# Routed phase: four output staging buffers instead of two, with a separate wait before the pair numbers are reloaded

A Trainium2 kernel in raw Bass, reviewed for correctness before it was run.

## The reference

~~~python
import numpy as np
import jax
import jax.numpy as jnp
def _softmax(x, axis=-1):
    return jax.nn.softmax(x, axis=axis)
def _gelu(x):
    return jax.nn.gelu(x, approximate=True)
def _silu(x):
    return jax.nn.silu(x)
def _sigmoid(x):
    return jax.nn.sigmoid(x)
def _layernorm(x, axis=-1, eps=1e-05):
    m = jnp.mean(x, axis=axis, keepdims=True)
    v = jnp.var(x, axis=axis, keepdims=True)
    return (x - m) / jnp.sqrt(v + eps)
def _scatter_add(tgt, idx, src, axis=0):
    return tgt.at[idx].add(src)
def _segment_sum(src, seg, n):
    return jax.ops.segment_sum(src, seg, n)
kernel_name = 'mk_adj_ffn_d1_adj_r2_8495fe'
def setup_inputs(seed: int=0):
    np.random.seed(seed)
    _w = jnp.asarray
    def _rec_inputs():
        import jax
        import jax.numpy as jnp
        _gk = jax.random.key(seed)
        x = -0.000929 + 1 * jax.random.normal(jax.random.fold_in(_gk, 1), (128, 128, 128), jnp.float32)
        _w = (1.0 + jnp.arange(128, dtype=jnp.float32)) ** (-0.5)
        _w = _w / _w.mean()
        _pij = jnp.clip(0.0625 * _w[:, None] * _w[None, :], 0.0, 1.0)
        _a = jax.random.uniform(jax.random.fold_in(_gk, 2), (128, 128, 128)) < _pij
        _a = jnp.logical_or(_a, jnp.eye(128, dtype=bool))
        _af = _a.astype(jnp.float32)
        adj = _af
        return (x, adj)
    x, adj = _rec_inputs()
    def _L0_gnn_setup():
        import jax, jax.numpy as jnp
        import numpy as np
        B, N = (1, 2048)
        D_IN, D_OUT, H = (128, 128, 8)
        HD = D_OUT // H
        NEG = -9000000000000000.0
        def _xavier(key, shape):
            lim = np.sqrt(6.0 / (shape[0] + shape[1])).astype(np.float32)
            return jax.random.uniform(key, shape, jnp.float32, -lim, lim)
        key = jax.random.key(seed)
        ks = jax.random.split(key, 8)
        x = jax.random.normal(ks[0], (B, N, D_IN), jnp.float32)
        adj = (jax.random.uniform(ks[1], (B, N, N)) < 0.05).astype(jnp.float32)
        idx = jnp.arange(N)
        adj = adj.at[:, idx, idx].set(1.0)
        Wq = _xavier(ks[2], (D_IN, D_OUT))
        bq = jnp.zeros((D_OUT,), jnp.float32)
        Wk = _xavier(ks[3], (D_IN, D_OUT))
        bk = jnp.zeros((D_OUT,), jnp.float32)
        Wv = _xavier(ks[4], (D_IN, D_OUT))
        bv = jnp.zeros((D_OUT,), jnp.float32)
        Wo = _xavier(ks[5], (D_OUT, D_OUT))
        bo = jnp.zeros((D_OUT,), jnp.float32)
        return dict(x=x, adj=adj, Wq=Wq, bq=bq, Wk=Wk, bk=bk, Wv=Wv, bv=bv, Wo=Wo, bo=bo)
    _L0_gnn_all = _L0_gnn_setup()
    _L0_gnn_in = {k: v for k, v in _L0_gnn_all.items() if k in ('Wq', 'bq', 'Wk', 'bk', 'Wv', 'bv', 'Wo', 'bo')}
    del _L0_gnn_all
    def _L0_ffn_setup():
        import jax, jax.numpy as jnp
        import numpy as np
        B, S, D, F, E, K = (8, 1024, 128, 512, 8, 2)
        key = jax.random.key(seed)
        ks = jax.random.split(key, 10)
        s = 0.02
        return {'x': jax.random.normal(ks[0], (B, S, D), dtype=jnp.float32), 'Wr': jax.random.normal(ks[1], (D, E), dtype=jnp.float32) * s, 'W1s': jax.random.normal(ks[2], (D, F), dtype=jnp.float32) * s, 'b1s': jnp.zeros((F,), dtype=jnp.float32), 'W2s': jax.random.normal(ks[3], (F, D), dtype=jnp.float32) * s, 'b2s': jnp.zeros((D,), dtype=jnp.float32), 'W1p': jax.random.normal(ks[4], (E, D, F), dtype=jnp.float32) * s, 'b1p': jnp.zeros((E, F), dtype=jnp.float32), 'W2p': jax.random.normal(ks[5], (E, F, D), dtype=jnp.float32) * s, 'b2p': jnp.zeros((E, D), dtype=jnp.float32)}
    _L0_ffn_all = _L0_ffn_setup()
    _L0_ffn_in = {k: v for k, v in _L0_ffn_all.items() if k in ('Wr', 'W1s', 'b1s', 'W2s', 'b2s', 'W1p', 'b1p', 'W2p', 'b2p')}
    del _L0_ffn_all
    return {'x': x, 'adj': adj, 'L0_gnn_Wq': _L0_gnn_in['Wq'], 'L0_gnn_bq': _L0_gnn_in['bq'], 'L0_gnn_Wk': _L0_gnn_in['Wk'], 'L0_gnn_bk': _L0_gnn_in['bk'], 'L0_gnn_Wv': _L0_gnn_in['Wv'], 'L0_gnn_bv': _L0_gnn_in['bv'], 'L0_gnn_Wo': _L0_gnn_in['Wo'], 'L0_gnn_bo': _L0_gnn_in['bo'], 'L0_ffn_Wr': _L0_ffn_in['Wr'], 'L0_ffn_W1s': _L0_ffn_in['W1s'], 'L0_ffn_b1s': _L0_ffn_in['b1s'], 'L0_ffn_W2s': _L0_ffn_in['W2s'], 'L0_ffn_b2s': _L0_ffn_in['b2s'], 'L0_ffn_W1p': _L0_ffn_in['W1p'], 'L0_ffn_b1p': _L0_ffn_in['b1p'], 'L0_ffn_W2p': _L0_ffn_in['W2p'], 'L0_ffn_b2p': _L0_ffn_in['b2p']}
def reference(x, adj, L0_gnn_Wq, L0_gnn_bq, L0_gnn_Wk, L0_gnn_bk, L0_gnn_Wv, L0_gnn_bv, L0_gnn_Wo, L0_gnn_bo, L0_ffn_Wr, L0_ffn_W1s, L0_ffn_b1s, L0_ffn_W2s, L0_ffn_b2s, L0_ffn_W1p, L0_ffn_b1p, L0_ffn_W2p, L0_ffn_b2p):
    import jax
    import jax.numpy as jnp
    def _L0_gnn_ref(x, adj, Wq, bq, Wk, bk, Wv, bv, Wo, bo):
        import jax, jax.numpy as jnp
        import numpy as np
        B, N = (1, 2048)
        D_IN, D_OUT, H = (128, 128, 8)
        HD = D_OUT // H
        NEG = -9000000000000000.0
        def _xavier(key, shape):
            lim = np.sqrt(6.0 / (shape[0] + shape[1])).astype(np.float32)
            return jax.random.uniform(key, shape, jnp.float32, -lim, lim)
        b, n, _ = x.shape
        def split_heads(t):
            return t.reshape(b, n, H, HD).transpose(0, 2, 1, 3)
        q = split_heads(x @ Wq + bq)
        k = split_heads(x @ Wk + bk)
        v = split_heads(x @ Wv + bv)
        scores = jnp.einsum('bhqd,bhkd->bhqk', q, k) / np.float32(np.sqrt(HD))
        scores = jnp.where(adj[:, None, :, :] > 0, scores, jnp.float32(NEG))
        attn = jax.nn.softmax(scores, axis=-1)
        out = jnp.einsum('bhqk,bhkd->bhqd', attn, v)
        out = out.transpose(0, 2, 1, 3).reshape(b, n, D_OUT)
        return out @ Wo + bo
    def _L0_ffn_ref(x, Wr, W1s, b1s, W2s, b2s, W1p, b1p, W2p, b2p):
        import jax, jax.numpy as jnp
        import numpy as np
        B, S, D, F, E, K = (8, 1024, 128, 512, 8, 2)
        gelu = lambda t: jax.nn.gelu(t, approximate=False)
        shared = gelu(x @ W1s + b1s) @ W2s + b2s
        rw = jax.nn.softmax(x @ Wr, axis=-1)
        topw, topi = jax.lax.top_k(rw, K)
        topw = topw / jnp.sum(topw, axis=-1, keepdims=True)
        mask = jnp.sum(jax.nn.one_hot(topi, E, dtype=topw.dtype) * topw[..., None], axis=-2)
        h = gelu(jnp.einsum('bsd,edf->bsef', x, W1p) + b1p)
        priv = jnp.einsum('bsef,efd->bsed', h, W2p) + b2p
        routed = jnp.einsum('bsed,bse->bsd', priv, mask)
        return shared + routed
    x = x + _L0_gnn_ref(_layernorm(x, axis=-1), adj, L0_gnn_Wq, L0_gnn_bq, L0_gnn_Wk, L0_gnn_bk, L0_gnn_Wv, L0_gnn_bv, L0_gnn_Wo, L0_gnn_bo)
    x = x + _L0_ffn_ref(_layernorm(x, axis=-1), L0_ffn_Wr, L0_ffn_W1s, L0_ffn_b1s, L0_ffn_W2s, L0_ffn_b2s, L0_ffn_W1p, L0_ffn_b1p, L0_ffn_W2p, L0_ffn_b2p)
    return x
_drawn_inputs = setup_inputs
def setup_inputs(seed=0):
    import zlib
    import numpy as np
    out = dict(_drawn_inputs(seed))
    spreads = {'L0_gnn_bq': (0.0, 0.1),
     'L0_gnn_bk': (0.0, 0.8),
     'L0_gnn_bv': (0.0, 0.1),
     'L0_gnn_bo': (0.0, 0.1),
     'L0_ffn_b1s': (0.0, 0.386),
     'L0_ffn_b2s': (0.0, 0.1),
     'L0_ffn_b1p': (0.0, 0.521),
     'L0_ffn_b2p': (0.0, 0.1)}
    factors = {}
    for name, (base, spread) in spreads.items():
        noise = np.random.default_rng([zlib.crc32(name.encode()), seed]).standard_normal(out[name].shape)
        drawn = base * np.exp(spread * noise) if base else spread * noise
        out[name] = jnp.asarray(drawn.astype(out[name].dtype))
    for name, factor in factors.items():
        out[name] = (out[name] * factor).astype(out[name].dtype)
    return out
~~~

## The kernel before

This version passed the check below.

Parts that the change does not touch are left out, as marked.

~~~python
from contextlib import ExitStack
import concourse.bass as bass
from concourse import mybir
ALU = mybir.AluOpType
ACT = mybir.ActivationFunctionType
AX_X = mybir.AxisListType.X
F32 = mybir.dt.float32
U32 = mybir.dt.uint32
I32 = mybir.dt.int32
F16 = mybir.dt.float16
BF16 = mybir.dt.bfloat16
P = 128
NT = 128
GT = 4
NG = NT // GT
H = 8
HD = 16
VW = 2 * HD
HH = H // 2
NEG = -9000000000000000.0
EPS = 1e-5
E = 8
EA = E + 1
FC = 4
F = FC * P
TOP = 2
SHARED = E
UT = GT * P
WHOLE = TOP * NT * P // UT - E
HALF = UT // 2
NU = WHOLE + (TOP * NT * P - WHOLE * UT) // HALF + E
ROW = P + 2
REGION = NT * P + UT
assert REGION % P == 0 and (E - 1) * REGION // P + NT <= 2048
BLANK = E * REGION
SENT = NG - 3
KEPT = NG
LATE = 2
NIN = 8
ASKED = 1
SCALE_COLS = (NT + 1) * E
XS = 64.0
WS = 64.0
HS = 16.0
def attention_phase(nc, ctx, d, x_res, x_rows, row_words, logits, rt, row_sent, xT_dram, slots_dram):
    def sb(name, shape, dt=F32):
        return ctx.enter_context(nc.sbuf_tensor(name, shape, dt))
    def ps(name, shape, dt=F32):
        return ctx.enter_context(nc.psum_tensor(name, shape, dt))
    def sem(name):
        return ctx.enter_context(nc.semaphore(name))
# ... lines 52 to 74 left out
    QT = sb("QT", [P, 2, GT * P])
    KT = sb("KT", [P, 2, 2, GT * P])
    V = sb("V", [P, 2, GT, H, VW])
# ... lines 78 to 97 left out
    S = ps("S", [P, 4, 512])
    PT = ps("PT", [P, HH, P])
    OD = ps("OD", [P, 512])
    ON = ps("ON", [P, 512])
    M0 = ps("M0", [P, 512])
    S_heads = S[:, :, 0:2 * P].rearrange("p r (e k) -> p r e k", e=2)
    RANK = ON[:, H * VW:H * VW + GT * E].rearrange("p (j e) -> p j e", e=E)
# ... lines 105 to 116 left out
    def wait(eng, name, count):
        if not (isinstance(count, int) and count <= 0):
            eng.wait_ge(s[name], count)
    def set_up(eng, g):
        if not isinstance(g, int):
            eng.wait_ge(prep, 4)
    LAST_ROWS = {NG - 2: xnT, NG - 1: QT[:, 1]}
# ... lines 124 to 127 left out
    def has(g, off=0, n=NG):
        return not isinstance(g, int) or 0 <= g - off < n
    M0_ORDER = [("aT", 2, "aT_sb"), ("out", 2, "x2_done"), ("xT", -1, "xT_sb"),
                ("Q", -1, "q_sb"), ("K", -1, "k_sb"), ("V", -1, "v_sb"), ("lg", 3, "lg_sb")]
    LAST = {(NG - 2, "aT"): S[:, 0], (NG - 2, "out"): S[:, 1], (NG - 1, "aT"): S[:, 2], (NG - 1, "out"): S[:, 3]}
    def last_bank(g, task):
        return LAST.get((g, task), M0) if isinstance(g, int) else M0
    def m0_free(pe, task, g):
        at = [t[0] for t in M0_ORDER].index(task)
# ... lines 137 to 150 left out
    def rows_turned(eng, g):
        if isinstance(g, int) and g in last_turned:
            eng.wait_ge(last_turned[g], GT * 16)
        else:
            wait(eng, "x2T_in", (g + 1) * GT * 16)
    NCONST = 13
# ... lines 157 to 160 left out
    def _(sp):
# ... lines 162 to 169 left out
        def load_x(g, q):
            if not isinstance(g, int) or g >= 2:
                sp.wait_ge(x_loaded[q], g // 2 * 16 if isinstance(g, int) else (g - q) * 8)
            sp.dma_start(x_res[:, bass.ds(g * GT, GT), :],
                         d["x"][bass.ds(g * GT, GT)].rearrange("b t c -> t b c")).then_inc(x_loaded[q], 16)
# ... lines 175 to 185 left out
        def turn_rows(g, q):
            done = last_turned[g] if isinstance(g, int) and g in last_turned else s["x2T_in"]
            for j in range(GT):
                sp.dma_start_transpose(xT[:, q, :, j * P:(j + 1) * P], rows16(g)[:, j].rearrange("p a c -> p (a c)"))\
                    .then_inc(done, 16)
        load_x(0, 0)
        load_adj(0, 0)
# ... lines 193 to 220 left out
        for g in range(NG - 6, NG - 2):
            if g + 1 == NG - 2:
                keep_rows(g + 1)
                store_xT(g, g % 2)
                turn_rows(g + 1, (g + 1) % 2)
            else:
                store_xT(g, g % 2)
                keep_rows(g + 1)
# ... lines 229 to 248 left out
    def _(pool):
# ... lines 250 to 276 left out
        def split(g):
# ... lines 278 to 288 left out
            set_up(pool, g)
            rows = rows16(g)
            if g in LAST_ROWS:
                wait(pool, "v_ps", NG)
                wait(pool, "s_ps", NT)
            else:
                wait(pool, "x2T_in", g * GT * 16)
                wait(pool, "rows_kept", 16 * g)
# ... lines 297 to 299 left out
            wait(pool, "xs2_done", g + 1)
            pool.tensor_copy(rows[:, :, 0], xc2[:]).then_inc(s["hi_done"], 1)
            wait(pool, "hi_done", g + 1)
            pool.tensor_tensor(rows[:, :, 1], xc2[:], rows[:, :, 0], ALU.subtract).then_inc(s["split_done"], 1)
        def mask(g, q):
            pool.wait_ge(adj_loaded[q], (g // 2 + 1) * 16)
            wait(pool, "s_ps", (g - 1) * GT)
            pool.tensor_scalar(negmask[:, q], adj[:, q], 0.0, NEG, ALU.is_le, ALU.mult).then_inc(s["mask_ready"], 1)
        def scatter(g, j, paced=None):
            if paced is not None and paced < NT:
                wait(pool, "s_ps", paced + 1)
            wait(pool, "slot_ready", g + 1)
            wait(pool, "rows_kept", 16 * (g + 1))
            if g:
                pool.wait_ge(row_sent[j], 16 * g)
            pool.indirect_dma_start(slots_dram, bass.IndirectOffsetOnAxis(ap=rt.pair_slot[:, g * GT + j, 0:1], axis=0),
                                    row_words[:, g * GT + j, :], None).then_inc(row_sent[j], 16)
        mask(0, 0)
# ... lines 318 to 341 left out
    def _(dve):
# ... lines 343 to 366 left out
        def stats1(g, q):
            set_up(dve, g)
            dve.wait_ge(x_loaded[q], (g // 2 + 1) * 16 if isinstance(g, int) else (g - q) * 8 + 16)
            wait(dve, "xn_ready", g - 1)
            wait(dve, "aggr1", g)
# ... lines 372 to 374 left out
        def gather1(g, q):
            wait(dve, "bn1_done", g + 1)
            if not isinstance(g, int):
                dve.memset(turn[:], 0.0)
            for j in range(GT):
# ... lines 380 to 452 left out
        def step(g, q):
# ... lines 454 to 460 left out
            for j in range(GT):
# ... lines 462 to 466 left out
                if j == 3 and has(g, 4):
                    place(g - 4, q, min(t - 2, NT) if isinstance(t, int) else t - 2)
                if has(t, 3, NT):
                    normalise(t - 3, g if j == 3 else g - 1, q if j == 3 else 1 - q, (j - 3) % GT)
                if j == 2 and has(g, -1):
                    keep_K(g + 1, 1 - q)
# ... lines 473 to 564 left out
    def _(pe):
# ... lines 566 to 568 left out
        def m0_task(task, g, q, step_g):
# ... lines 570 to 575 left out
            elif task in "QK":
                m0_free(pe, task, step_g)
                mm = pe.matmul(M0[:, :], (wq if task == "Q" else wk)[:], xnT[:], start=True, stop=True)
                mm.then_inc(s["q_ps" if task == "Q" else "k_ps"], 1)
            elif task == "V":
                m0_free(pe, task, step_g)
# ... lines 582 to 585 left out
            elif task == "aT":
                wait(pe, "norm_done", (g + 1) * GT)
                bank = last_bank(g, task)
                if bank is not M0:
                    wait(pe, "sub_done", NT)
                else:
                    m0_free(pe, task, step_g)
                for j in range(GT):
                    mm = pe.transpose(bank[:, j * P:(j + 1) * P], attn[:, q, j].rearrange("p h c -> p (h c)"), ident[:])
                mm.then_inc(s["aT_ps"], 1)
            elif task == "out":
                wait(pe, "aT_sb", g + 1)
                bank = last_bank(g, task)
                if bank is M0:
                    m0_free(pe, task, step_g)
                for j in range(GT):
                    mm = pe.matmul(bank[:, j * P:(j + 1) * P], attnT[:, j * P:(j + 1) * P], wo[:], start=True, stop=True)
                mm.then_inc(s["out_ps"], 1)
            elif task == "lg":
                rows_turned(pe, g)
                if isinstance(g, int) and g >= NG - 3:
                    wait(pe, "lg_sb", g)
                else:
                    m0_free(pe, task, step_g)
                for j in range(GT):
# ... lines 611 to 624 left out
        def step(g, q):
            for j in range(GT):
# ... lines 627 to 630 left out
                if has(t, 0, NT):
# ... lines 632 to 636 left out
                    for r in range(4):
                        rows = slice(32 * r, 32 * r + 32)
                        pe.matmul(S_heads[:, r], QT[rows, q, j * P:(j + 1) * P], KT[rows, q, :, j * P:(j + 1) * P],
                                  start=True, stop=False)
                    for r in range(4):
# ... lines 642 to 644 left out
                if j == 3 and has(g, 4):
                    rank(g - 4, q, min(t - 3, NT) if isinstance(t, int) else t - 3)
                if tasks[0] and has(tasks[0][1]):
                    m0_task(*tasks[0], g)
# ... lines 649 to 667 left out
                if has(t, 2, NT):
                    vq, vj = (q, j - 2) if j >= 2 else (1 - q, j + 2)
                    if vj == 0:
                        wait(pe, "v_sb", g + 1)
# ... lines 672 to 680 left out
        def turn_probs(half):
            if half == 0:
                wait(pe, "exp_done", NT)
                wait(pe, "pt_sb", 2 * (NT - 1))
            else:
                wait(pe, "pt_sb", 2 * (NT - 1) + 1)
            for h in range(HH):
# ... lines 688 to 721 left out
def router_phase(nc, ctx, d, f, rt, logits, row_words, row_sent, xT_dram, slots_dram):
    def sb(name, shape, dt=F32):
        return ctx.enter_context(nc.sbuf_tensor(name, shape, dt))
    def sem(name):
        return ctx.enter_context(nc.semaphore(name))
    CH = 8
    CT = NT // CH
# ... lines 729 to 733 left out
    NB = EA * FC
    bias_rows = sb("bias_rows", [NB, P])
    R = f.Y[:, :].rearrange("p b j c -> p b (j c)")
# ... lines 737 to 775 left out
    def _(pool):
        for g in range(SENT, KEPT):
# ... lines 778 to 781 left out
            for j in range(GT):
                pool.wait_ge(row_sent[j], 16 * g)
                pool.indirect_dma_start(slots_dram, bass.IndirectOffsetOnAxis(ap=rt.pair_slot[:, g * GT + j, 0:1], axis=0),
                                        row_words[:, g * GT + j, :], None).then_inc(row_sent[j], 16)
        for j in range(GT):
# ... lines 787 to 791 left out
    def _(pe):
# ... lines 793 to 806 left out
        for c in range(CH):
            for b in range(2):
                first, end = max(c * CT, b * NT // 2), (b + 1) * NT // 2
                if first < end:
                    pe.matmul(R_tiles[:, first:end], counts[:, c], rt.later[:, (first - c * CT) * E:(end - c * CT) * E],
                              start=False, stop=c == (CH if b else CH // 2) - 1)
        pe.matmul(totals, rt.ones[:], counts1, start=True, stop=False)
        for c in range(CH):
# ... lines 815 to 822 left out
            dve.wait_ge(routed, steps[0])
        def wide(v):
            return v.unsqueeze(2).to_broadcast([P, NT, E])
        def over_tiles(v):
            return v.unsqueeze(1).to_broadcast([P, NT, E])
        keys = over_tiles(rt.keys[:])
        then(dve.tensor_reduce(m2[:], logits[:], AX_X, ALU.max))
        dve.tensor_tensor(diff[:], m2[:], rt.top1[:], ALU.subtract).then_inc(diff_ready, 1)
        then(dve.tensor_tensor(eq, logits[:], wide(m2[:]), ALU.is_equal))
        then(dve.tensor_tensor(eq, eq, keys, ALU.mult))
        then(dve.tensor_reduce(key[:], eq, AX_X, ALU.max))
        dve.tensor_tensor(pick2, wide(key[:]), keys, ALU.is_equal).then_inc(pick2_ready, 1)
        dve.wait_ge(counts_ps, 1)
        dve.tensor_copy(counts, chunk_counts.unsqueeze(2).to_broadcast([P, CH, P])).then_inc(counts_sb, 1)
        dve.wait_ge(ranks_ps, 1)
        then(dve.tensor_tensor(eq, R_tiles, pick2, ALU.mult))
        with nc.allow_low_precision(reason="whole numbers below 2 ** 24"):
            then(dve.tensor_reduce(rt.pair_slot[:, :, 1], eq, AX_X, ALU.add))
        then(dve.tensor_copy(rt.tot[:], totals))
        dve.wait_ge(b2_loaded, 16)
class Ffn:
    def __init__(self, nc, ctx, logits):
        def ps(name, shape, dt=F32):
            return ctx.enter_context(nc.psum_tensor(name, shape, dt))
        def sb(name, shape, dt=F32):
            return ctx.enter_context(nc.sbuf_tensor(name, shape, dt))
        self.w1 = sb("w1", [P, 2, EA, F], F16)
        self.w2 = sb("w2", [P, 2, EA, FC, P], F16)
        self.biases = sb("biases", [P, EA, FC])
        self.b2 = logits[:, :, :].rearrange("p t e -> p (t e)").rearrange("p (e c) -> p e c", c=P)
        self.b2s = sb("b2s_rows", [P, P])
        self.scaled_by_act = FC - 1
        self.hid = sb("hid", [P, FC, F])
        self.Z = ps("Z", [P, FC, UT])
        self.Y = ps("Y", [P, 2, GT, P])
        self.B6 = ps("B6", [P, 512])
        self.B7 = ps("B7", [P, 512])
        self.h16 = sb("h16", [P, 2, 2, FC, F], F16)
        self.pieces = [self.h16[:, b] for b in range(2)]
        self.xT = sb("xTu", [P, 2, 2, UT], F16)
        self.ident = sb("ident_f", [P, P])
    def semaphores(self, nc, ctx, kind):
        def sem(name):
            return ctx.enter_context(nc.semaphore(f"{name}_{kind}"))
        self.xT_ready = [sem("xT_ready0"), sem("xT_ready1")]
        self.z_ps, self.gelu_done, self.hi_done, self.lo_done = sem("z_ps"), sem("gelu"), sem("hhi"), sem("hlo")
        self.y_ps, self.y_read = sem("y_ps"), sem("y_read")
        self.scaled = sem("scaled")
    def places_for_rows(self, nc, ctx, x_rows):
        spare = x_rows[:, :, :].rearrange("p t c -> p (t c)")
        at = NIN * 2 * UT
        self.rows_in = spare[:, 0:at].rearrange("p (n a t) -> p n a t", n=NIN, a=2)
        self.pair_of = [spare[:, at + n * 2 * GT:at + (n + 1) * 2 * GT].bitcast(U32) for n in range(NIN)]
        self.turned = [ctx.enter_context(nc.semaphore(f"rows_turned{n}")) for n in range(NIN)]
        self.numbers_in = [ctx.enter_context(nc.semaphore(f"numbers_in{n}")) for n in range(NIN)]
    def ask_for_rows(self, sp, unit_start, slots_dram, u, n, w):
        row = sp.value_load(unit_start[0:1, bass.ds(u, 1)], min_val=0, max_val=BLANK)
        sp.dma_start_transpose(self.rows_in[:, n, :, 0:w], slots_dram.bitcast(F16)[bass.ds(row, w), 0:2 * P])\
            .then_inc(self.turned[n], 16)
        sp.dma_start(self.pair_of[n][:, 0:w // P].unsqueeze(2),
                     slots_dram[bass.ds(row, w), P:P + 1].rearrange("(j p) o -> p j o", p=P),
                     allow_slow_non_contiguous=True).then_inc(self.numbers_in[n], 16)
    def piece(self, b):
        return self.pieces[b % len(self.pieces)]
    def bank(self, b, c):
        if b % 2 and c >= FC - 2:
            return (self.B6, self.B7)[c - (FC - 2)]
        return self.Z[:, c]
    def hidden(self, pe, u, e, b, w=UT):
        for c in range(FC):
            back = 2 if c >= FC - 2 else 1
            if not (isinstance(u, int) and u < back):
                pe.wait_ge(self.gelu_done, u * FC + (c + 1 - back * FC))
            for n, (k, m) in enumerate(((0, 0), (0, 1), (1, 0))):
                mm = pe.matmul(self.bank(b, c)[:, 0:w], self.w1[:, k, :, c * P:(c + 1) * P][:, e, :], self.xT[:, b, m, 0:w],
                               start=n == 0, stop=n == 2)
            mm.then_inc(self.z_ps, 1)
    def output(self, pe, u, e, b, w=UT):
        pe.wait_ge(self.lo_done, u * FC + FC)
        if not (isinstance(u, int) and u < 2):
            pe.wait_ge(self.y_read, u - 1)
        for j in range(w // P):
            for c in range(FC):
                for n, (k, m) in enumerate(((0, 0), (0, 1), (1, 0))):
                    mm = pe.matmul(self.Y[:, b % 2, j], self.piece(b)[:, k, c, j * P:(j + 1) * P], self.w2[:, m, :, c][:, e, :],
                                   start=c == 0 and n == 0, stop=c == FC - 1 and n == 2)
        mm.then_inc(self.y_ps, 1)
    def activate(self, act, u, bias, b, w=UT):
        def hi(c):
            act.wait_ge(self.gelu_done, u * FC + c + 1)
            if c == 0 and not (isinstance(u, int) and u < len(self.pieces)):
                act.wait_ge(self.y_ps, u + 1 - len(self.pieces))
            act.activation(self.piece(b)[:, 0, c, 0:w], self.hid[:, c, 0:w], ACT.Copy, scale=HS).then_inc(self.hi_done, 1)
        for c in range(FC):
            act.wait_ge(self.z_ps, u * FC + c + 1)
            if not (isinstance(u, int) and u == 0):
                act.wait_ge(self.lo_done, u * FC + (c + 1 - FC))
            if 0 < c <= self.scaled_by_act:
                hi(c - 1)
            act.activation(self.hid[:, c, 0:w], self.bank(b, c)[:, 0:w], ACT.Gelu, bias=bias[:, c:c + 1],
                           scale=1.0 / (XS * WS)).then_inc(self.gelu_done, 1)
        if self.scaled_by_act == FC:
            hi(FC - 1)
    def lows(self, dve, u, b, w=UT):
        for c in range(FC):
            if c < self.scaled_by_act:
                dve.wait_ge(self.hi_done, u * self.scaled_by_act + c + 1)
            else:
                dve.wait_ge(self.gelu_done, u * FC + c + 1)
                dve.tensor_scalar(self.piece(b)[:, 0, c, 0:w], self.hid[:, c, 0:w], HS, None, ALU.mult).then_inc(self.scaled, 1)
                dve.wait_ge(self.scaled, u * (FC - self.scaled_by_act) + c - self.scaled_by_act + 1)
            dve.scalar_tensor_tensor(out=self.piece(b)[:, 1, c, 0:w], in0=self.hid[:, c, 0:w], scalar=HS,
                                     in1=self.piece(b)[:, 0, c, 0:w], op0=ALU.mult, op1=ALU.subtract).then_inc(self.lo_done, 1)
def shared_phase(nc, ctx, d, f, rt, x_res, pair_weight, x_rows, row_words, row_sent, xT_dram, slots_dram):
    def sb(name, shape, dt=F32):
        return ctx.enter_context(nc.sbuf_tensor(name, shape, dt))
    def sem(name):
        return ctx.enter_context(nc.semaphore(name))
    NW = TOP * E
    NS = 4
# ... lines 943 to 946 left out
    FREED = 7
    STAGE = 12
# ... lines 949 to 970 left out
    U = NG
    w_src = [d["W1p"][e] for e in range(E)] + [d["W2p"][e].rearrange("(c p) d -> p c d", p=P) for e in range(E)]
    def w_parts(n):
        return [f.w1[:, k, n] if n < E else f.w2[:, k, n - E].rearrange("p c d -> p (c d)") for k in range(2)]
    def rows_gone(eng):
        for j in range(GT):
            eng.wait_ge(row_sent[j], 16 * (NG + FREED))
    @block.sync
    def _(sp):
# ... lines 980 to 982 left out
        def stage_weight(n):
            if n >= NS:
                sp.wait_ge(w_split, n - NS + 1)
            st = stage[:, n % NS]
            sp.dma_start(st if n < E else st.rearrange("p (c d) -> p c d", c=FC), w_src[n]).then_inc(w_staged[n % NS], 16)
        def blank_rows(at):
            sp.dma_start(slots_dram[bass.ds(at, UT), :].rearrange("(p j) c -> p j c", p=P),
                         blank[:].unsqueeze(1).to_broadcast([P, GT, ROW])).then_inc(blanked, 16)
        staged = 0
# ... lines 992 to 1013 left out
        for u in range(ASKED):
            f.ask_for_rows(sp, rt.unit_start, slots_dram, u, u, UT)
    @block.gpsimd
    def _(pool):
        pool.memset(blank[:, 0:P], 0)
        pool.memset(blank[:, P + 1:ROW], 0).then_inc(blank_ready, 1)
        def scatter(t, k):
            j = t % GT
            pool.wait_ge(row_sent[j], 16 * (k * NG + t // GT))
            pool.indirect_dma_start(slots_dram, bass.IndirectOffsetOnAxis(ap=rt.pair_slot[:, t, k:k + 1], axis=0),
                                    row_words[:, t, :], None).then_inc(row_sent[j], 16)
        for u in range(NG):
# ... lines 1026 to 1032 left out
    def _(pe):
        def unit(u, b):
            pe.wait_ge(f.xT_ready[b], u * 8 + 16 if b == 0 else u * 8 + 8)
            f.hidden(pe, u, SHARED, b)
            if not (isinstance(u, int) and u < 1):
                f.output(pe, u - 1, SHARED, 1 - b)
        unit(0, 0)
# ... lines 1040 to 1056 left out
    def _(dve):
# ... lines 1058 to 1081 left out
        def whole_units_of_experts():
            then(dve.tensor_scalar(upto[:], upto[:], float(WHOLE), None, ALU.min))
            then(dve.memset(whole[:, E:E + 1], 0.0))
            then(dve.tensor_copy(whole[:, 0:1], upto[:, 0:1]))
            then(dve.tensor_tensor(whole[:, 1:E], upto[:, 1:E], upto[:, 0:E - 1], ALU.subtract))
            then(dve.tensor_scalar(stride[:], whole[:, 0:E], -float(UT), float(REGION), ALU.mult, ALU.add))
        def rows_left_over():
            then(dve.scalar_tensor_tensor(out=need[:], in0=whole[:, 0:E], scalar=-float(UT), in1=count[:],
                                          op0=ALU.mult, op1=ALU.add))
            then(dve.tensor_scalar(need[:], need[:], float(HALF - 1), None, ALU.add))
            then(dve.tensor_copy(need_i[:], need[:]))
            then(dve.tensor_scalar(need_i[:], need_i[:], HALF.bit_length() - 1, None, ALU.logical_shift_right))
            then(dve.tensor_copy(need[:], need_i[:]))
            then(dve.tensor_scalar(last[:, 0:1], need[:, 0:1], float(WHOLE), None, ALU.add))
        def running_half_units(some):
            for e in some:
                then(dve.tensor_tensor(last[:, e:e + 1], last[:, e - 1:e], need[:, e:e + 1], ALU.add))
        def strides_of_half_units():
            then(dve.tensor_tensor(half_stride[:], whole[:, 1:E + 1], whole[:, 0:E], ALU.subtract))
            then(dve.tensor_scalar(half_stride[:], half_stride[:], float(UT), float(REGION), ALU.mult, ALU.add))
            then(dve.scalar_tensor_tensor(out=half_stride[:], in0=need[:], scalar=-float(HALF), in1=half_stride[:],
                                          op0=ALU.mult, op1=ALU.add))
            then(dve.tensor_scalar(first[:, 0:1], whole[:, 0:1], float(UT), -float(WHOLE * HALF), ALU.mult, ALU.add))
        def table_of_units():
            dve.wait_ge(c_loaded, 32)
            for units, ends, strides in ((slice(0, WHOLE), upto, stride), (slice(WHOLE, NU), last, half_stride)):
                n = units.stop - units.start
                then(dve.tensor_tensor(passed[:, units], ends[0:1].unsqueeze(1).to_broadcast([1, n, E]),
                                       unit_ids[:, units].unsqueeze(2).to_broadcast([1, n, E]), ALU.is_le))
                then(dve.tensor_tensor(terms[:, units], passed[:, units], strides[0:1].unsqueeze(1).to_broadcast([1, n, E]),
                                       ALU.mult))
        def experts_of_units():
            then(dve.tensor_reduce(expert_f[:], passed, AX_X, ALU.add))
            then(dve.tensor_reduce(start_f[:], terms, AX_X, ALU.add))
            then(dve.tensor_scalar(expert_f[:], expert_f[:], float(E - 1), None, ALU.min))
            then(dve.tensor_copy(rt.unit_expert[:], expert_f[:]))
        def starts_of_units():
            then(dve.tensor_scalar(start_f[:, WHOLE:NU], start_f[:, WHOLE:NU], first[0:1, 0:1], None, ALU.add))
            for units, rows in ((slice(0, WHOLE), UT), (slice(WHOLE, NU), HALF)):
                then(dve.scalar_tensor_tensor(out=start_f[:, units], in0=unit_ids[:, units], scalar=float(rows),
                                              in1=start_f[:, units], op0=ALU.mult, op1=ALU.add))
            then(dve.tensor_scalar(start_f[:], start_f[:], float(BLANK), None, ALU.min))
            dve.tensor_copy(rt.unit_start[:], start_f[:]).then_inc(units_listed, 1)
        def split_weight(n):
            hi, lo = w_parts(n)
            dve.wait_ge(w_staged[n % NS], 16 * (n // NS + 1))
            dve.tensor_scalar(hi, stage[:, n % NS], WS, None, ALU.mult).then_inc(w_hi, 1)
            dve.wait_ge(w_hi, n + 1)
            dve.scalar_tensor_tensor(out=lo, in0=stage[:, n % NS], scalar=WS, in1=hi,
                                     op0=ALU.mult, op1=ALU.subtract).then_inc(w_split, 1)
        dve.wait_ge(b2_in, 16)
        dve.tensor_tensor(f.b2, f.b2, f.b2s[:].unsqueeze(1).to_broadcast([P, E, P]), ALU.add).then_inc(b2_added, 1)
        split = 0
        for u in range(U):
            f.lows(dve, u, u % 2)
            if u >= 1:
                add(u - 1, 1 - u % 2)
            if u == 3:
                weights_of_pairs()
            if u == 4:
                units_of_experts()
            if u == 5:
                running_whole_units(range(1, E))
            if u == 6:
                whole_units_of_experts()
            if u == 7:
                rows_left_over()
            if u == 8:
                running_half_units(range(1, E))
            if u == 9:
                strides_of_half_units()
            if u == STAGE:
                rows_gone(dve)
                table_of_units()
            if u == STAGE + 1:
                experts_of_units()
            if u == STAGE + 2:
                starts_of_units()
            if u > STAGE and split < NW:
                split_weight(split)
                split += 1
        add(U - 1, 1)
def routed_phase(nc, ctx, d, f, x_rows, unit_expert, unit_start, slots_dram, pairs_dram):
    def sem(name):
        return ctx.enter_context(nc.semaphore(name))
    f.semaphores(nc, ctx, "r")
    spare = x_rows[:, :, :].rearrange("p t c -> p (t c)")
    NY = 2
    LEAD = 6
    f.xT, pair_of, turned, numbers_in = f.rows_in, f.pair_of, f.turned, f.numbers_in
    at = NIN * 2 * (UT + GT)
    y_sb = [spare[:, at + n * 2 * UT:at + (n + 1) * 2 * UT].bitcast(F32).rearrange("p (j c) -> p j c", c=P)
            for n in range(NY)]
    at += NY * 2 * UT
    f.pieces = f.pieces + [spare[:, at + n * 2 * FC * UT:at + (n + 1) * 2 * FC * UT].rearrange("p (k c t) -> p k c t", k=2, c=FC)
                           for n in range(2)]
    f.scaled_by_act = FC - 2
    sent = [sem(f"y_sent{n}") for n in range(NY)]
    block = ctx.enter_context(nc.Block())
    U = NU
    def whole_units(eng, unit):
        for u in range(NIN):
            unit(u, u, UT, UT)
        with eng.Fori(1, WHOLE // NIN) as r:
            for n in range(NIN):
                unit(NIN * r + n, n, UT, UT)
    def octets(eng, unit):
        whole_units(eng, unit)
        for n in range(NIN):
            unit(WHOLE + n, n, HALF, HALF if n >= LATE else UT)
        with eng.Fori(WHOLE // NIN + 1, NU // NIN) as r:
            for n in range(NIN):
                unit(NIN * r + n, n, HALF, HALF)
    def turns(u, n, buffers):
        return (u - n) * (16 // buffers)
    def early(u, n=0):
        return isinstance(u, int) and u < n
    @block.sync
    def _(sp):
        def load(u, n, w, w1):
            if not early(u, LEAD):
                sp.wait_ge(f.y_read, u + 1 - LEAD)
            if not early(u, ASKED):
                f.ask_for_rows(sp, unit_start, slots_dram, u, n, w)
        octets(sp, load)
    @block.gpsimd
    def _(pool):
        def send(u, n, w):
            pool.wait_ge(f.y_read, u + 1)
            pool.wait_ge(numbers_in[n], turns(u, n, NIN) + 16)
            for j in range(w // P):
                if j == 2 and u + LATE + 1 < U:
                    pool.wait_ge(f.z_ps, (u + LATE + 1) * FC + 3)
                pool.indirect_dma_start(
                    pairs_dram,
                    bass.IndirectOffsetOnAxis(ap=pair_of[n][:, j:j + 1], axis=0),
                    y_sb[n % NY][:, j], None,
                    bounds_check=TOP * NT * P - 1, oob_is_err=False).then_inc(sent[n % NY], 16)
        for u in range(NU):
            send(u, u % NIN, UT if u < WHOLE else HALF)
        for n in range(NY):
            pool.wait_ge(sent[n], 16 * (WHOLE * GT + (NU - WHOLE) * HALF // P) // NY)
    @block.tensor
    def _(pe):
        def expert(u):
            return pe.value_load(unit_expert[0:1, bass.ds(u, 1)], min_val=0, max_val=E - 1)
        chosen = [None] * NIN
        def unit(u, n, w, w1):
            pe.wait_ge(turned[n], turns(u, n, NIN) + 16)
            chosen[n] = expert(u)
            f.hidden(pe, u, chosen[n], n, w)
            if not early(u, LATE):
                e = chosen[(n - LATE) % NIN] if n >= LATE or isinstance(u, int) and u >= WHOLE + LATE else expert(u - LATE)
                f.output(pe, u - LATE, e, (n - LATE) % NIN, w1)
        whole_units(pe, unit)
        for u in range(WHOLE, U):
            unit(u, u % NIN, HALF, HALF if u >= WHOLE + LATE else UT)
        for u in range(U - LATE, U):
            f.output(pe, u, chosen[u % NIN], u % NIN, HALF)
    @block.scalar
    def _(act):
        def unit(u, n, w, w1):
            e = act.value_load(unit_expert[0:1, bass.ds(u, 1)], min_val=0, max_val=E - 1)
            f.activate(act, u, f.biases[:, e], n, w)
        octets(act, unit)
    @block.vector
    def _(dve):
        def sends_before(u, n, w):
            if w == UT:
                return turns(u, n, NY) * GT
            return turns(WHOLE, 0, NY) * GT + (turns(u, n, NY) - turns(WHOLE, 0, NY)) * (HALF // P)
        def keep_y(u, n, w):
            e = dve.value_load(unit_expert[0:1, bass.ds(u, 1)], min_val=0, max_val=E - 1)
            dve.wait_ge(f.y_ps, u + 1)
            if not early(u, NY):
                dve.wait_ge(sent[n % NY], sends_before(u, n % NY, w))
            dve.scalar_tensor_tensor(out=y_sb[n % NY][:, 0:w // P], in0=f.Y[:, n % 2, 0:w // P], scalar=1.0 / (HS * WS),
                                     in1=f.b2[:, bass.ds(e, 1)].to_broadcast([P, w // P, P]),
                                     op0=ALU.mult, op1=ALU.add).then_inc(f.y_read, 1)
        def unit(u, n, w, w1):
            f.lows(dve, u, n, w)
            if not early(u, LATE):
                keep_y(u - LATE, (n - LATE) % NIN, w1)
        octets(dve, unit)
        for u in range(U - LATE, U):
            keep_y(u, u % NIN, HALF)
def combine_phase(nc, ctx, x_res, pair_weight, pairs_dram, out):
    def sem(name):
        return ctx.enter_context(nc.semaphore(name))
    CT = 8
    NB = 3
    y = ctx.enter_context(nc.sbuf_tensor("y_pairs", [P, NB, TOP, CT, P], F32))
    loaded = [sem(f"pairs_in{n}") for n in range(NB)]
    first_added, both_added, stored = sem("first_added"), sem("both_added"), sem("stored")
    block = ctx.enter_context(nc.Block())
    steps = NT // CT
    pairs = pairs_dram[0:TOP * NT * P, :].rearrange("(k p t) c -> p k t c", k=TOP, p=P)
    @block.sync
    def _(sp):
        for i in range(steps):
            if i >= NB:
                sp.wait_ge(both_added, i - NB + 1)
            for k in range(TOP):
                sp.dma_start(y[:, i % NB, k], pairs[:, k, i * CT:(i + 1) * CT, :]).then_inc(loaded[i % NB], 16)
    @block.scalar
    def _(act):
        for i in range(steps):
            act.wait_ge(both_added, i + 1)
            act.dma_start(out[i * CT:(i + 1) * CT].rearrange("b t c -> t b c"),
                          x_res[:, i * CT:(i + 1) * CT, :]).then_inc(stored, 16)
        act.wait_ge(stored, 16 * steps)
    @block.vector
    def _(dve):
        for i in range(steps):
            dve.wait_ge(loaded[i % NB], 16 * TOP * (i // NB + 1))
            for k in range(TOP):
                if k:
                    dve.wait_ge(first_added, i + 1)
                for t in range(CT):
                    xt = x_res[:, i * CT + t, :]
                    ins = dve.scalar_tensor_tensor(out=xt, in0=y[:, i % NB, k, t],
                                                   scalar=pair_weight[:, i * CT + t, k:k + 1], in1=xt,
                                                   op0=ALU.mult, op1=ALU.add)
                ins.then_inc(both_added if k else first_added, 1)
class Routing:
    def __init__(self, nc, ctx):
        def sb(name, shape, dt=F32):
            return ctx.enter_context(nc.sbuf_tensor(name, shape, dt))
# ... lines 1310 to 1319 left out
        self.unit_expert = sb("unit_expert", [1, NU], I32)
        self.unit_start = sb("unit_start", [1, NU], I32)
def build(nc, d, out):
    xT_dram = nc.dram_tensor("xT_dram", (NG, P, 2, UT), F16).ap()
    slots_dram = nc.dram_tensor("slots_dram", (BLANK + UT, ROW), U32).ap()
    pairs_dram = nc.dram_tensor("pairs_dram", (TOP * NT * P, P), F32).ap()
    with ExitStack() as whole:
        def sb(name, shape, dt=F32, ctx=whole):
            return ctx.enter_context(nc.sbuf_tensor(name, shape, dt))
        x_res = sb("x_res", [P, NT, P])
        pair_weight = sb("pair_weight", [P, NT, TOP])
        with ExitStack() as mid:
# ... lines 1332 to 1335 left out
            row_sent = [mid.enter_context(nc.semaphore(f"row_sent{i}")) for i in range(GT)]
            with ExitStack() as ctx:
                attention_phase(nc, ctx, d, x_res, x_rows, row_words, logits, rt, row_sent, xT_dram, slots_dram)
            f = Ffn(nc, mid, logits)
            f.semaphores(nc, mid, "s")
            f.places_for_rows(nc, mid, x_rows)
            with ExitStack() as ctx:
                router_phase(nc, ctx, d, f, rt, logits, row_words, row_sent, xT_dram, slots_dram)
            with ExitStack() as ctx:
                shared_phase(nc, ctx, d, f, rt, x_res, pair_weight, x_rows, row_words, row_sent, xT_dram, slots_dram)
            with ExitStack() as ctx:
                routed_phase(nc, ctx, d, f, x_rows, rt.unit_expert, rt.unit_start, slots_dram, pairs_dram)
        with ExitStack() as ctx:
            combine_phase(nc, ctx, x_res, pair_weight, pairs_dram, out)
_INS = ["x", "adj"] + ["L0_gnn_" + n for n in ("Wq", "bq", "Wk", "bk", "Wv", "bv", "Wo", "bo")] + \
       ["L0_ffn_" + n for n in ("Wr", "W1s", "b1s", "W2s", "b2s", "W1p", "b1p", "W2p", "b2p")]
def kernel(**inputs):
# ... lines 1353 to 1369 left out
    for name, a in arrays.items():
        fed[f"in_{name}_dram"] = a
        d[name.split("_")[-1] if name in _INS else name] = nc.dram_tensor(
            f"in_{name}_dram", a.shape, _mybir.dt.from_np(a.dtype), kind="ExternalInput").ap()
    out = nc.dram_tensor("out_0_dram", (NT, P, P), _mybir.dt.float32, kind="ExternalOutput").ap()
# ... lines 1375 to 1378 left out
~~~

## The change

The routed experts' outputs are staged in SBUF and scattered to `pairs_dram`. Going from two staging buffers to four lets the vector engine run further ahead of the scatters. With four buffers, the old chain through `y_read` no longer shows that a unit's scatters have finished reading `pair_of[n]` when the unit eight later reloads it. `ask_for_rows` therefore takes an optional wait, placed between the row transpose and the load of the numbers, and `sends_before` is generalised to count the sends for either reuse distance.

~~~diff
--- before.py
+++ after.py
@@ -874,12 +874,14 @@
         self.rows_in = spare[:, 0:at].rearrange("p (n a t) -> p n a t", n=NIN, a=2)
         self.pair_of = [spare[:, at + n * 2 * GT:at + (n + 1) * 2 * GT].bitcast(U32) for n in range(NIN)]
         self.turned = [ctx.enter_context(nc.semaphore(f"rows_turned{n}")) for n in range(NIN)]
         self.numbers_in = [ctx.enter_context(nc.semaphore(f"numbers_in{n}")) for n in range(NIN)]
-    def ask_for_rows(self, sp, unit_start, slots_dram, u, n, w):
+    def ask_for_rows(self, sp, unit_start, slots_dram, u, n, w, after=None):
         row = sp.value_load(unit_start[0:1, bass.ds(u, 1)], min_val=0, max_val=BLANK)
         sp.dma_start_transpose(self.rows_in[:, n, :, 0:w], slots_dram.bitcast(F16)[bass.ds(row, w), 0:2 * P])\
             .then_inc(self.turned[n], 16)
+        if after is not None:
+            sp.wait_ge(*after)
         sp.dma_start(self.pair_of[n][:, 0:w // P].unsqueeze(2),
                      slots_dram[bass.ds(row, w), P:P + 1].rearrange("(j p) o -> p j o", p=P),
                      allow_slow_non_contiguous=True).then_inc(self.numbers_in[n], 16)
     def piece(self, b):
@@ -1165,9 +1167,9 @@
     def sem(name):
         return ctx.enter_context(nc.semaphore(name))
     f.semaphores(nc, ctx, "r")
     spare = x_rows[:, :, :].rearrange("p t c -> p (t c)")
-    NY = 2
+    NY = 4
     LEAD = 6
     f.xT, pair_of, turned, numbers_in = f.rows_in, f.pair_of, f.turned, f.numbers_in
     at = NIN * 2 * (UT + GT)
     y_sb = [spare[:, at + n * 2 * UT:at + (n + 1) * 2 * UT].bitcast(F32).rearrange("p (j c) -> p j c", c=P)
@@ -1193,17 +1195,25 @@
             for n in range(NIN):
                 unit(NIN * r + n, n, HALF, HALF)
     def turns(u, n, buffers):
         return (u - n) * (16 // buffers)
+    def sends_before(u, n, w, units=NY):
+        n, done = n % NY, (units - NY) // NY
+        if w == UT:
+            return turns(u, n, NY) * GT - done * GT * 16
+        rows = HALF // P
+        sends = turns(WHOLE, 0, NY) * GT + (turns(u, n, NY) - turns(WHOLE, 0, NY)) * rows - done * rows * 16
+        return sends
     def early(u, n=0):
         return isinstance(u, int) and u < n
     @block.sync
     def _(sp):
         def load(u, n, w, w1):
+            after = None if early(u, NIN) else (sent[n % NY], sends_before(u, n, w, NIN))
             if not early(u, LEAD):
                 sp.wait_ge(f.y_read, u + 1 - LEAD)
             if not early(u, ASKED):
-                f.ask_for_rows(sp, unit_start, slots_dram, u, n, w)
+                f.ask_for_rows(sp, unit_start, slots_dram, u, n, w, after)
         octets(sp, load)
     @block.gpsimd
     def _(pool):
         def send(u, n, w):
@@ -1245,12 +1255,8 @@
             f.activate(act, u, f.biases[:, e], n, w)
         octets(act, unit)
     @block.vector
     def _(dve):
-        def sends_before(u, n, w):
-            if w == UT:
-                return turns(u, n, NY) * GT
-            return turns(WHOLE, 0, NY) * GT + (turns(u, n, NY) - turns(WHOLE, 0, NY)) * (HALF // P)
         def keep_y(u, n, w):
             e = dve.value_load(unit_expert[0:1, bass.ds(u, 1)], min_val=0, max_val=E - 1)
             dve.wait_ge(f.y_ps, u + 1)
             if not early(u, NY):
~~~

## The check

The check is the build for the chip, then a run in the instruction-level simulator with its race detector on. The run must end, and the outputs must be finite and agree with the reference within bounds. The ways it can end:

A. it passes
B. a data race: two accesses to the same memory (SBUF, PSUM or DRAM) that nothing orders, a PSUM bank conflict among them
C. a semaphore race: a wait that different increments can meet, or an increment or clear that is not ordered with a wait and can change what the wait sees
D. deadlock or hang: instructions wait on each other for ever, whether the build finds the cycle, the simulator stops, or the run times out
E. NaN or inf turns up in an output or on the way
F. wrong values: finite, but they differ from the reference by more than the check allows
G. a read of memory that was never written or still holds another tile's data, or an access out of bounds
H. the build refuses the kernel: no space, an operand or instruction that the hardware rules do not allow, or a check of the builder such as low-precision accumulation
I. the chip stops the program with an error

## The review, before the run

Constants: WHOLE = 56, NU = 80, NIN = 8, NY = 4, UT = 512, HALF = 256. A whole unit sends 4 scatters (+64 on `sent[u % 4]`), and a half unit sends 2 (+32).

**Space.** In fp16 elements of `x_rows`, the rows and numbers end at 8256, `y_sb` at 12352 and the two extra pieces at 20544. A row of `x_rows` must hold ROW = 130 words, so 128 rows give about 33280. The views are disjoint and aligned for the bitcast. All row scatters must have landed before unit 0 is read back, so the larger overlay is safe.

**`y_sb` reuse.** `keep_y` waits for `sends_before(u, n % NY, w)` with done = 0. For u = 6 this is 64 (unit 2). For u = 56..59 it is 896 = 14·64. For u = 60 it is 928. All are exact. `early(u, NY)` skips only units 0..3. The final pool wait is 16·272/4 = 1088 = 14·64 + 6·32, which is right.

**`pair_of` reuse.** The new wait is really needed. `y_read >= u - 5` shows that `keep_y(u-6)` ran, and with NY = 4 that covers sends only through u-10, while buffer n was last read by send(u-8). The wait should therefore be the total through u-8:
- u = 8: 128 - 64 = 64, unit 0. Exact.
- u = 12: 192 - 64 = 128, units 0 and 4. Exact.
- u = 60: 896 + 32 - 32 = 896, through unit 52. Exact.
- u = 64: 896 + 64 - 32 = 928, through unit 56. Exact.
- u = 56..59: w is HALF, so the result is 896 - `done * rows * 16` = 896 - 32 = 864. The unit to be discounted, u-4 = 52..55, is a whole unit worth 64. The total through u-8 is 13·64 = 832.

**Least trusted place: the wait at 864.** It falls inside the batch of four scatters of unit 52 (likewise 53, 54, 55), which carries the semaphore from 832 to 896. The pool issues j = 0 and 1, waits only on `f.z_ps`, then issues j = 2 and 3, all on the same `sent[n % NY]`. It never waits for one scatter to complete before the next.

The Trainium skill's DMA page says DMAs in one queue are not ordered in completion, and that two in flight on one semaphore can fill each other's count. So 864 can be met by j = 0 and 1, by j = 0 and 2, or by partial completions of several.

Elsewhere the code avoids this. `load_x` waits `x_loaded[q]` and `scatter` waits `row_sent[j]` before reusing a semaphore, while group waits ask for the whole total. The other `sent` waits fall on batch boundaries. Batches are ordered because `keep_y` waits for the previous one before `y_read` releases the next.

**Data hazard there.** There is none. 864 is stronger than the needed 832, and all of unit u-8's sends come before any of unit u-4's.

**Deadlock.** At load(56), SP needs sends j = 0 and 1 of unit 52. Those need output(52), which PE reaches at unit 54, already loaded. For u = 57..59, the earlier sends' `z_ps` waits reach at most unit 57, whose transpose is already issued when load(59) waits. There is no cycle.

**Others.** `rows_in` is still guarded by `y_read`, and `Y` banks and piece reuse are unchanged. `ASKED` calls leave `after` as None, and `early(u, NIN)` covers units 0..7. The register arithmetic has the same shape as before. Numerics are untouched, and scatter destinations are distinct or dropped as out of bounds.

The question is whether the race detector objects to a wait in the middle of an unordered batch. The care taken over every other DMA semaphore suggests that it does.

Chances: A 22%, B 4%, C 67%, D 3%, E 0.5%, F 1%, G 1%, H 1%, I 0.5%.

Forecast: C

## The result

The version failed with a semaphore race.

~~~text
SemaphoreRace: SP (I-18264) waits for semaphore $236 y_sent0 >= 864, which can be met by Pool (I-8861) (incremented it to 784), Pool (I-8864) (incremented it to 800), Pool (I-8868) (incremented it to 816), Pool (I-8871) (incremented it to 832), Pool (I-8921) (incremented it to 848), Pool (I-8924) (incremented it to 864) and also by Pool (I-8861) (incremented it to 784), Pool (I-8864) (incremented it to 800), Pool (I-8868) (incremented it to 816), Pool (I-8871) (incremented it to 832), Pool (I-8928) (incremented it to 880), Pool (I-8931) (incremented it to 896): on hardware the wait may pass after either.
~~~

## The repair

A later version passed the same check. Against the failing version:

~~~diff
--- before.py
+++ after.py
@@ -1190,31 +1190,32 @@
     def octets(eng, unit):
         whole_units(eng, unit)
         for n in range(NIN):
             unit(WHOLE + n, n, HALF, HALF if n >= LATE else UT)
         with eng.Fori(WHOLE // NIN + 1, NU // NIN) as r:
             for n in range(NIN):
                 unit(NIN * r + n, n, HALF, HALF)
     def turns(u, n, buffers):
         return (u - n) * (16 // buffers)
-    def sends_before(u, n, w, units=NY):
-        n, done = n % NY, (units - NY) // NY
+    def sends_before(u, n, w):
         if w == UT:
-            return turns(u, n, NY) * GT - done * GT * 16
-        rows = HALF // P
-        sends = turns(WHOLE, 0, NY) * GT + (turns(u, n, NY) - turns(WHOLE, 0, NY)) * rows - done * rows * 16
-        return sends
+            return turns(u, n, NY) * GT
+        return turns(WHOLE, 0, NY) * GT + (turns(u, n, NY) - turns(WHOLE, 0, NY)) * (HALF // P)
+    def sends_behind(u, n, w):
+        if isinstance(u, int):
+            return sends_before(u - NY, n % NY, UT if u - NY < WHOLE else HALF)
+        return sends_before(u, n % NY, w) - 16 * w // P
     def early(u, n=0):
         return isinstance(u, int) and u < n
     @block.sync
     def _(sp):
         def load(u, n, w, w1):
-            after = None if early(u, NIN) else (sent[n % NY], sends_before(u, n, w, NIN))
+            after = None if early(u, NIN) else (sent[n % NY], sends_behind(u, n, w))
             if not early(u, LEAD):
                 sp.wait_ge(f.y_read, u + 1 - LEAD)
             if not early(u, ASKED):
                 f.ask_for_rows(sp, unit_start, slots_dram, u, n, w, after)
         octets(sp, load)
     @block.gpsimd
     def _(pool):
         def send(u, n, w):
             pool.wait_ge(f.y_read, u + 1)
~~~

## Why

The fault is in the changed `sends_before`, used by `load` with `units=NIN`:

`sends = turns(WHOLE, 0, NY) * GT + (turns(u, n, NY) - turns(WHOLE, 0, NY)) * rows - done * rows * 16`

The wait should ask for all scatters on `sent[n % NY]` through unit u-8, the last user of `pair_of[n]`. The code takes the total before unit u, which is the total through u-4, and subtracts one unit's worth. It sizes that unit by the `w` of unit u. For u = 56 to 59, `w` is HALF, because `octets` calls `unit(WHOLE + n, n, HALF, ...)`. The unit being discounted is 52 to 55, and those are whole units. A whole unit sends four scatters, worth 64; the code subtracts 2 · 16 = 32.

At u = 56: `turns(56, 0, 4)` is 224, so the total before it is 896 and the wait is 896 - 32 = 864. The right value is 896 - 64 = 832. The other loads on `y_sent0` give multiples of 64 (units 8 to 52) or at least 896 (units 60 and later). So the wait in the message, `y_sent0 >= 864`, belongs to load(56).

The message follows from the order of events.

- SP waits for `y_read` at 51 before this load. `keep_y(48)` lies behind that and had waited for 768, so increments up to 768 are settled.
- The four that lead to 784, 800, 816 and 832 are unit 48's scatters.
- The four that lead to 848, 864, 880 and 896 are unit 52's. The pool issues them on one semaphore and never waits for one to complete before issuing the next.
- All of unit 48's and any two of unit 52's reach 864. The tool names 848 and 864 as one pair, and 880 and 896 as the other.

Unit 48's four stand in both sets because `keep_y(52)` waits for 832 before it releases unit 52's sends through `y_read`.

In the repair, the line that removes the fault is in the new `sends_behind`:

`return sends_before(u - NY, n % NY, UT if u - NY < WHOLE else HALF)`

It is used when `u` is an integer. It computes the total before unit u-4 and takes the width from that unit. For u = 56 it gives 52 · 16 = 832, and for 57 to 59 the same on the other three semaphores. This is a cure. The wait now falls on the end of a batch, no scatter of unit 52 can be counted towards it, and it is exactly what the reuse of `pair_of` needs.

The rest of the repair changes no value. Loads that reach this wait with an integer `u` are 56 to 63, and for 60 to 63 old and new agree (896 at u = 60). For the loop trips, `sends_before(u, n % NY, w) - 16 * w // P` subtracts 64 or 32, as before. That is right there, because units u and u-4 have the same width. The plain `sends_before` gives `keep_y` the numbers it had.

`NY = 4`, the `after` argument and the place of the wait all stay in the repaired version, so they were not the fault.

The message names only `y_sent0`. By the same arithmetic, loads 57 to 59 wait for 864 on the other three semaphores. That they would be reported as well is not run.

## On a chip

By the code, probably no harm: `keep_y(52)` holds back unit 52's scatters until `sent[0]` is at 832, so whichever of them bring it to 864, every scatter of unit 48, the last reader of `pair_of[0]`, has already landed. The wait is only longer than needed. The Trainium skill's page on DMA does confirm that DMAs sharing a semaphore can fill each other's count, so the ambiguity is real on hardware, but here no data depends on it; no chip run is shown.

## The review in hindsight

The review named the fault and the letter. The deciding step was to put numbers on the first four half-width units instead of trusting the formula: "896 - `done * rows * 16` = 896 - 32 = 864. The unit to be discounted, u-4 = 52..55, is a whole unit worth 64." It then placed 864 inside unit 52's batch of four scatters and saw that the pool does not order them.

It also separated this from a data race by noting that 864 is stronger than the 832 that is needed, which the repair's value bears out.

One weak point: it left the detector's verdict to "The care taken over every other DMA semaphore suggests that it does". Its own earlier sentence, that 864 can be met by j = 0 and 1 or by j = 0 and 2, was the firmer reason. Two different pairs from unit 52 reach 864 with nothing to order them, so different increments can meet the wait, which is how outcome C is worded.

## What to carry to other kernels

Where a semaphore total is found by subtracting the work of a skipped unit, size that unit by its own width and evaluate the formula at the first trips after the width changes. Several DMAs in flight on one semaphore complete in no fixed order, so a wait on it should fall on the end of a batch whose successor cannot start before that total is reached. A wait that asks for too much can protect the data and still be a semaphore race.
